# A change to a kernel

A Trainium2 kernel in raw Bass. Each change is traced through the code before it is run; then its result is given, and at the end why.

## The inputs

From the reference program:

~~~python
kernel_name = 'mk_seq_postln_d1_jaxref_r8_fe4c9a'
~~~

The reference program's inputs, by name, type and shape:

~~~text
L0_attn_X: float32 [32, 256, 128]
L0_attn_Wq: float32 [2, 8, 128, 16]
L0_attn_Wk: float32 [2, 8, 128, 16]
L0_attn_Wv: float32 [2, 8, 128, 16]
L0_attn_W_G: float32 [2, 128, 128]
L0_attn_W_O: float32 [2, 128, 128]
L0_attn_gn_w: float32 [2, 128]
L0_attn_gn_b: float32 [2, 128]
L0_attn_ln1_w: float32 [2, 128]
L0_attn_ln1_b: float32 [2, 128]
L0_attn_ln2_w: float32 [2, 128]
L0_attn_ln2_b: float32 [2, 128]
L0_attn_ffn_w1: float32 [2, 128, 512]
L0_attn_ffn_b1: float32 [2, 512]
L0_attn_ffn_w2: float32 [2, 512, 128]
L0_attn_ffn_b2: float32 [2, 128]
L0_ffn_ln_g: float32 [128]
L0_ffn_ln_b: float32 [128]
L0_ffn_wq: float32 [128, 128]
L0_ffn_wk: float32 [128, 128]
L0_ffn_wv: float32 [128, 128]
L0_ffn_wo: float32 [128, 128]
L0_ffn_gate_w: float32 [8, 128]
L0_ffn_w1: float32 [8, 128, 512]
L0_ffn_b1: float32 [8, 512]
L0_ffn_w2: float32 [8, 512, 128]
L0_ffn_b2: float32 [8, 128]
~~~

## The kernel

This version passes the check below. Parts that the changes do not touch are left out, as marked.

~~~python
from contextlib import ExitStack
import concourse.bass as bass
from concourse import mybir
F32 = mybir.dt.float32
BF16 = mybir.dt.bfloat16
ALU = mybir.AluOpType
ACT = mybir.ActivationFunctionType
AX = mybir.AxisListType
P = 128
D = 128
FFN = 512
NF = FFN // P
LAYERS = 2
SEQS, L = 32, 256
UNIT = 512
NC = UNIT // P
SPU = UNIT // L
UNITS = SEQS // SPU
# ... lines 19 to 26 stand in the diff
HEADS = SPU * RH
STACK_DMAS = 2 * TERMS
AH, AE = 32, 4
QUADS = 4
TILES = AH // QUADS
SLOT = 8
EXPERTS = 8
VW = 2 * AE
def flat(t):
    return t.rearrange("p a b -> p (a b)")
def layer_norm_stats(nc, dve, src, bn, mv, halves_done, halves_seen, done, count):
    for c in range(NC):
        last = nc.vector.bn_stats(bn[:, c], src[:, c])
    last.then_inc(halves_done, 1)
    dve.wait_ge(halves_done, count)
    dve.sem_inc(halves_seen, 1)
    for c in range(NC):
        last = nc.vector.bn_aggr(mv[:, c], bn[:, c])
    last.then_inc(done, 1)
# ... lines 46 to 50 left out
def normalise(nc, dve, src, dst, mv, rstd, rstd_done, count, done):
    dve.wait_ge(rstd_done, count)
    for c in range(NC):
        last = nc.vector.tensor_scalar(dst[:, c], src[:, c], mv[:, c, 0:1], rstd[:, c:c + 1],
                                       ALU.subtract, ALU.mult)
    last.then_inc(done, 1)
def retention_block(nc, bank, x1_all, X, Wq, Wk, Wv, W_G, W_O, gn_w, gn_b, ln1_w, ln1_b, ln2_w, ln2_b,
                    ffn_w1, ffn_b1, ffn_w2, ffn_b2, c_xpos, c_mask, c_ident):
    x_units = X.rearrange("(n s) (h p) d -> p n (s h) d", s=SPU, p=P)
    with ExitStack() as ctx:
        def sb(name, shape, dt=F32):
            return ctx.enter_context(nc.sbuf_tensor(name, shape, dt))
        def two(name, shape, dt=F32):
            return [sb(f"{name}{u}", shape, dt) for u in range(2)]
        used = []
        def sem(name):
            used.append(nc.alloc_semaphore(name))
            return used[-1]
        def sems(names):
            return [[sem(f"{n}_{u}") for u in range(2)] for n in names.split()]
# ... lines 71 to 99 left out
        part = two("part", [P, 2, PARTS, UNIT], BF16)
# ... lines 101 to 107 left out
        PB = 4
        prob = [[sb(f"prob{u}{i}", [P, 3, P]) for i in range(PB)] for u in range(2)]
# ... lines 110 to 115 left out
        stacks_free = sem("stacks_free")
        loaded, turned_w, padded = sem("weights_loaded"), sem("weights_turned"), sem("v_pad_zeroed")
# ... lines 118 to 124 left out
        part_done = [sems(f"{q}_part0 {q}_part1 {q}_part2") for q in "qk"]
        part_left = sems("q_left k_left")
        stacked, = sems("stacked")
        v_ready, tanh_done, gate_done, gates_done = sems("v_ready tanh_done gate_done gates_done")
# ... lines 129 to 138 left out
        def norm_count(it, l, second=0):
# ... lines 140 to 160 left out
        def _(sp):
            for dst, src in loads:
                with nc.allow_non_contiguous_dma("weights, once"):
                    sp.dma_start(dst, src).then_inc(loaded, 16)
            with sp.Fori(0, TURNS) as it:
# ... lines 166 to 171 left out
                for l in range(LAYERS):
                    n = sp.snap(it * LAYERS + (l + 1))
                    for u in range(2):
                        sp.wait_ge(pv_mm[u], (n - 1) * HEADS)
                        sp.sem_inc(stacks_free, 1)
                        for i, (stack, parts) in enumerate(((q_stack, Q_PART), (k_stack, K_PART))):
                            for p in range(PARTS):
                                sp.wait_ge(part_done[i][p][u], n)
                                for t in range(TERMS):
                                    if parts[t] == p:
                                        sp.dma_start(stack[u][t * RE:(t + 1) * RE], part[u][:, i, p]
                                                     ).then_inc(stacked[u], 16)
# ... lines 184 to 190 left out
        def _(pe):
# ... lines 192 to 215 left out
            with pe.Fori(0, TURNS) as it:
                for l in range(LAYERS):
# ... lines 218 to 238 left out
                    for u in range(2):
                        pe.wait_ge(stacked[u], n * (16 * STACK_DMAS))
                        pe.wait_ge(rotated[1][u], n)
                        pe.wait_ge(v_ready[u], n)
# ... lines 243 to 283 left out
        def _(act):
            act.wait_ge(loaded, all_loaded)
            act.wait_ge(padded, 1)
            with act.Fori(0, TURNS) as it:
                for l in range(LAYERS):
# ... lines 289 to 293 left out
                    for u in range(2):
                        act.wait_ge(stacked[u], (n - 1) * (16 * STACK_DMAS))
                        for i in range(2):
                            act.wait_ge(full[i][u], n)
                            nc.scalar.activation(part[u][:, i, 0], qk[u][:, i], ACT.Copy
                                                 ).then_inc(part_done[i][0][u], 1)
                    for u in range(2):
# ... lines 301 to 305 left out
                        a.then_inc(v_ready[u], 1)
# ... lines 307 to 314 left out
                    for u in range(2):
                        act.wait_ge(pv_mm[u], n * HEADS)
                        nc.scalar.activation(y[u][:], B(u, 1)[:], ACT.Copy).then_inc(y_done[u], 1)
# ... lines 318 to 322 left out
                    for u in range(2):
                        act.wait_ge(z_turn[u], n)
                        nc.scalar.activation(zT[u][:], B(u, 3)[:], ACT.Copy).then_inc(zT_done[u], 1)
# ... lines 326 to 363 left out
        def _(dve):
            dve.wait_ge(loaded, all_loaded)
            for l in range(LAYERS):
                for i in range(2):
                    src = wqk_raw[:, l, i].rearrange("p h e -> p e h")
# ... lines 369 to 378 left out
            with dve.Fori(0, TURNS) as it:
                for l in range(LAYERS):
                    n = it * LAYERS + (l + 1)
                    src = xin if l == 0 else res
# ... lines 383 to 391 left out
                    for u in range(2):
# ... lines 393 to 405 left out
                        for i in range(2):
                            dve.wait_ge(part_done[i][0][u], n)
                            nc.vector.tensor_tensor(qk[u][:, i], qk[u][:, i], part[u][:, i, 0], ALU.subtract
                                                    ).then_inc(part_left[i][u], 1)
                            dve.wait_ge(part_left[i][u], n)
                            nc.vector.tensor_copy(part[u][:, i, 1], qk[u][:, i]).then_inc(part_done[i][1][u], 1)
                            dve.wait_ge(part_done[i][1][u], n)
                            nc.vector.tensor_tensor(part[u][:, i, 2], qk[u][:, i], part[u][:, i, 1], ALU.subtract
                                                    ).then_inc(part_done[i][2][u], 1)
# ... lines 415 to 425 left out
                    for u in range(2):
# ... lines 427 to 430 left out
                        nc.vector.tensor_scalar(g_stat[u][:], g_sum[u][:], 1.0 / RE, None, ALU.mult
# ... lines 432 to 435 left out
                    for u in range(2):
# ... lines 437 to 440 left out
                        nc.vector.tensor_scalar(g_stat[u][:], g_sum[u][:], 1.0 / RE, EPS, ALU.mult, ALU.add
                                                ).then_inc(g_var[u], 1)
                    for u in range(2):
                        dve.wait_ge(g_sd[u], n)
                        nc.vector.reciprocal(g_stat[u][:], g_sum[u][:]).then_inc(g_root[u], 1)
                        dve.wait_ge(g_root[u], n)
                        nc.vector.tensor_tensor(by_head(y[u][:]), by_head(flat(dev[u])), per_head(g_stat[u]), ALU.mult
# ... lines 448 to 450 left out
                        nc.vector.scalar_tensor_tensor(y[u][:], y[u][:], 0.5, flat(gate_w[u]), ALU.mult, ALU.mult
                                                       ).then_inc(g_scaled[u], 1)
                        dve.wait_ge(g_scaled[u], n)
                        nc.vector.scalar_tensor_tensor(flat(dev[u]), flat(gate_b[u]), 0.5, y[u][:], ALU.mult, ALU.add
                                                       ).then_inc(z_done[u], 1)
                    for u in range(2):
                        dve.wait_ge(o_mm[u], n)
                        nc.vector.tensor_tensor(flat(res[u]), B(u, 0)[:], flat(src[u]), ALU.add
# ... lines 459 to 461 left out
                    for u in range(2):
                        normalise(nc, dve, res[u], xh[u], mv[u], rstd[u], n_root[u], norm_count(it, l, 1), n2_done[u])
# ... lines 464 to 470 left out
                    nc.vector.tensor_tensor(resb[u][:], res[u][:], xin[u][:], ALU.add).then_inc(x_summed[u], 1)
                    dve.wait_ge(x_summed[u], it + 1)
                    layer_norm_stats(nc, dve, resb[u], bn[u], mv[u], n_half[u], n_seen[u], n_stat[u], norm_count(it, LAYERS))
# ... lines 474 to 490 stand in the diff
        def two(name, shape, dt=F32):
            return [sb(f"{name}{u}", shape, dt) for u in range(2)]
        sem = nc.alloc_semaphore
# ... lines 494 to 496 left out
        minus_one, zero = sb("minus_one", [P, 2, QUADS, TILES]), sb("zero", [P, 2, QUADS, TILES])
        g_s = sb("g_s", [P, 2])
        wqk_raw = sb("a_wqk_raw", [P, 2, D])
        wqk_p = sb("wqk_p", [P, 2, QUADS, AE, TILES])
        wv_s = sb("a_wv", [P, D])
        wo_p = sb("wo_p", [P, D])
        w1_s, w2_s = two("a_w1", [P, FFN]), two("a_w2", [P, NF, D])
        b1_s, b2_s = two("a_b1", [P, NF]), two("a_b2", [P, D])
        x_ln = sb("x_ln", [P, NC, D])
        bn, mv, var, rstd = sb("a_bn", [P, NC, 6]), sb("a_mv", [P, NC, 2]), sb("a_var", [P, NC]), sb("a_rstd", [P, NC])
        xh = sb("a_xh", [P, NC, D])
# ... lines 508 to 514 stand in the diff
        m_neg, m_left = sb("m_neg", [P, 2, QUADS, TILES]), sb("m_left", [P, 2, QUADS, TILES])
# ... lines 516 to 528 stand in the diff
        x_ln_in, n_half, n_seen, n_stat, n_var, n_root, xh_done = map(sem, (
            "x_ln_in", "an_half", "an_seen", "an_stat", "an_var", "an_root", "xh_done"))
        x_turn, hT_done = sem("x_turn"), sem("hT_done")
# ... lines 532 to 538 stand in the diff
        m_neg_done, m_part0, m_left_done, m_part1, m_part2, m_turn, mT_done, m_in = map(sem, (
            "m_neg_done", "m_part0", "m_left_done", "m_part1", "m_part2", "m_turn", "mT_done", "m_in"))
        sums_inv, att_done, o_mm, x_res_in, o_done, o_turn, oT_done = map(sem, (
            "sums_inv", "att_done", "ao_mm", "x_res_in", "o_done", "o_turn", "oT_done"))
        w_in, f1_mm, gelu, f2_mm, x_b2_done, y_sum = map(sem, (
            "w_in", "af1_mm", "a_gelu", "af2_mm", "x_b2_done", "y_sum"))
        n2_half, n2_seen, n2_stat, n2_var, n2_root, y_ready, stored, sp_seen = map(sem, (
            "n2_half", "n2_seen", "n2_stat", "n2_var", "n2_root", "y_ready", "stored", "sp_seen"))
        W_DMAS = 4
        def wait(eng, s, n):
            if not isinstance(n, int) or n > 0:
                eng.wait_ge(s, n)
        def chunk(t, c):
# ... lines 552 to 557 stand in the diff
        loads = [(ident[:], c_ident), (wqk_raw[:, 0], wq), (wqk_raw[:, 1], wk), (wv_s[:], wv),
                 (g_s[:, 0:1], ln_g.rearrange("(p a) -> p a", a=1)), (g_s[:, 1:2], ln_b.rearrange("(p a) -> p a", a=1))]
        wo_rows = wo.rearrange("(t j d) n -> j d t n", j=QUADS, d=AE)
        for j in range(QUADS):
            for d in range(AE):
                r = (j * AE + d) * TILES
                loads.append((wo_p[r:r + TILES], wo_rows[j, d]))
# ... lines 565 to 567 left out
        def _(sp):
            for dst, src in loads:
                with nc.allow_non_contiguous_dma("weights, once"):
                    sp.dma_start(dst, src).then_inc(loaded, 16)
            def load_x_ln(p):
                p, n = sp.snap(p), sp.snap(p * 1)
                wait(sp, xh_done, n)
                sp.dma_start(x_ln[:].unsqueeze(1), x1_all[:, bass.ds(p, 1)]).then_inc(x_ln_in, 16)
            def load_x_res(p):
                p, n = sp.snap(p), sp.snap(p * 1)
                wait(sp, o_done, n)
                sp.sem_inc(sp_seen, 1)
                wait(sp, x_b2_done, n)
                sp.dma_start(x_res[:].unsqueeze(1), x1_all[:, bass.ds(p, 1)]).then_inc(x_res_in, 16)
            def load_expert(p, e, u):
                e = sp.snap(e)
                if u == 1 or not isinstance(p, int):
                    wait(sp, f2_mm, p - 1)
                    sp.sem_inc(sp_seen, 1)
                    wait(sp, x_b2_done, p - 1)
                    sp.sem_inc(sp_seen, 1)
                with nc.allow_non_contiguous_dma("bias by feature"):
                    sp.dma_start(w1_s[u][:].unsqueeze(1), w1.rearrange("e p n -> p e n")[:, bass.ds(e, 1)]
                                 ).then_inc(w_in, 16)
                    sp.dma_start(w2_s[u][:].unsqueeze(1), w2.rearrange("e (f p) n -> p e f n", p=P)[:, bass.ds(e, 1)]
                                 ).then_inc(w_in, 16)
                    sp.dma_start(b1_s[u][:].unsqueeze(1), b1.rearrange("e (f p) -> p e f", p=P)[:, bass.ds(e, 1)]
# ... lines 595 to 618 stand in the diff
                sp.sem_inc(sp_seen, 1)
                wait(sp, pv_out, (h + 1) * (TILES // 2))
# ... lines 621 to 631 stand in the diff
                        g = MAX_AT[k]
# ... lines 633 to 649 stand in the diff
                            spread_parts(it * 2 + 2 + u, u)
                    if k == F2_AT[0] + 3:
# ... lines 652 to 654 left out
            load_x_ln(0)
            load_expert(0, 0, 0)
# ... lines 657 to 663 stand in the diff
            sp.wait_ge(stored, 16 * UNITS)
        @block.tensor
        def _(pe):
            pe.wait_ge(loaded, all_loaded)
            pe.wait_ge(ready_dve, 1)
            pe.wait_ge(ready_pool, 1)
# ... lines 670 to 676 stand in the diff
            def prep_qk(p, i):
                wait(pe, hT_done, p + 1)
                if i == 1:
                    wait(pe, part_left[0], p + 1)
                nc.tensor.matmul(PREP[:], wqk_p[:, i].rearrange("p j d t -> p (j d t)"), hT[:], start=True, stop=True
                                 ).then_inc(qk_mm[i], 1)
            def prep_v(p):
                wait(pe, part_left[1], p + 1)
                for c in range(NC):
                    t = nc.tensor.matmul(chunk(PREP, c), chunk(hT, c), wv_s[:], start=True, stop=True)
# ... lines 687 to 692 stand in the diff
            def a_fill(it, a, f):
# ... lines 694 to 705 stand in the diff
                u, s, t = where(T)
# ... lines 707 to 719 stand in the diff
                wait(pe, b_exp, (n + 1) * FILLS)
                if T % 2 == 0:
                    wait(pe, pv_out, it * (SLOTS // 2) + T // 2)
                if t == 0 and s == 0:
                    wait(pe, v_ready, it * 2 + (T // PAIR_TILES + 1))
                for k in range(2):
                    for j in range(QUADS):
                        m = nc.tensor.matmul(PV_BANK[32 * j:32 * j + VW, (T % 2) * L:(T % 2 + 1) * L],
                                             v_ones[u][:, 2 * s + k, QUADS * t + j], prob[T % 2][:, k, j],
                                             start=(k == 0), stop=(k == 1), skip_group_check=True)
                m.then_inc(pv_mm, 1)
            def project(p):
                wait(pe, att_done, p * 2 + 2)
                wait(pe, y_sum, p)
                for c in range(NC):
                    t = nc.tensor.matmul(chunk(TAIL, c), chunk(att, c), wo_p[:], start=True, stop=True)
                t.then_inc(o_mm, 1)
            def turn_o(p):
                wait(pe, o_done, p + 1)
# ... lines 739 to 748 stand in the diff
                nc.tensor.matmul((PREP, TAIL)[f % 2][:], w1_s[u][:, f * P:(f + 1) * P], oT[:], start=True, stop=True
                                 ).then_inc(f1_mm, 1)
            def expert_out(p, u):
                wait(pe, gelu, (p + 1) * NF)
                for c in range(NC):
                    for f in range(NF):
                        t = nc.tensor.matmul(chunk(TAIL, c), chunk(hidden[:, f], c), w2_s[u][:, f],
                                             start=(f == 0), stop=(f == NF - 1))
                t.then_inc(f2_mm, 1)
            def slots(it, last):
                for k in range(SLOTS):
                    T, a = FIRST + k, FIRST + LEAD + k
                    for f in range(FILLS):
                        for u in range(2):
                            p = it * 2 + 2 + u
# ... lines 764 to 778 stand in the diff
                                project(p)
# ... lines 780 to 799 stand in the diff
                        if not (last and a >= SLOTS):
                            a_fill(it, a, f)
                        if f == 1 and not (last and T > SLOTS):
                            times_v(it, T - 1)
                    for u in range(2):
                        if k == F2_AT[u]:
                            expert_out(it * 2 + u, u)
            for p in range(2):
                prep_turn(p)
                prep_qk(p, 0)
# ... lines 810 to 818 stand in the diff
                    a_fill(0, T + LEAD, f)
                    if f == 1 and T >= 1:
# ... lines 821 to 825 left out
        def _(act):
# ... lines 827 to 829 left out
            def scale_hT(p):
                wait(act, x_turn, p + 1)
                nc.scalar.activation(hT[:], PREP[:], ACT.Identity, scale=g_s[:, 0:1], bias=g_s[:, 1:2]
# ... lines 833 to 839 stand in the diff
                wait(act, part_left[i], p + 1)
                nc.scalar.activation(part[:, i, 1], left[:], ACT.Copy).then_inc(part_done[i][1], 1)
            def keep_v(p, u):
                wait(act, v_mm, p + 1)
                wait(act, pv_mm, (p - 1) * PAIR_TILES)
                nc.scalar.activation(v_ones[u][:, :, :, 0:AE], PREP[:].rearrange("p (c h d) -> p c h d", c=NC, d=AE),
                                     ACT.Copy).then_inc(v_ready, 1)
            def keep_max(h):
                wait(act, m_in, h * (16 * QUADS))
                wait(act, m_turn, h + 1)
                nc.scalar.activation(mT[:], PREP[:, 0:L], ACT.Copy).then_inc(mT_done, 1)
            def exp(it, T, f):
                n = T * FILLS + f
                wait(act, b_mm, it * (SLOTS * FILLS) + (n + 1))
# ... lines 854 to 867 stand in the diff
                wait(act, f1_mm, p * NF)
                nc.scalar.activation(oT[:], TAIL[:], ACT.Copy).then_inc(oT_done, 1)
            def gelus(p, u):
                wait(act, f2_mm, p)
                for f in range(NF):
                    wait(act, f1_mm, p * NF + (f + 1))
                    nc.scalar.activation(hidden[:, f], (PREP, TAIL)[f % 2][:], ACT.Gelu, bias=b1_s[u][:, f:f + 1]
                                         ).then_inc(gelu, 1)
            def slots(it, last):
                for k in range(SLOTS):
                    T = FIRST + k
                    for u in range(2):
                        p = it * 2 + 2 + u
                        if not last:
                            if k == TURN_AT[u]:
                                scale_hT(p)
                            for i, at in enumerate((Q_AT, K_AT)):
                                if k == at[u]:
                                    first_part(p, i)
                            if k == V_AT[u]:
                                keep_v(p, u)
                        if k == OT_AT[u]:
                            keep_oT(it * 2 + u)
                        if k == F1_AT[u]:
                            gelus(it * 2 + u, u)
                    if k in MAX_AT and not (last and MAX_AT[k] > 3):
                        keep_max(it * 4 + MAX_AT[k])
                    for f in range(FILLS):
                        if not (last and T >= SLOTS):
                            exp(it, T, f)
                        if f == 1:
                            for u in range(2):
                                for i, at in enumerate((Q_AT, K_AT)):
                                    if k == at[u] and not last:
                                        second_part(it * 2 + 2 + u, i)
                        if f == 2 and T % 2 == 0 and not (last and T > SLOTS):
                            keep_pv(it, T - 1)
            for p in range(2):
                scale_hT(p)
                for i in range(2):
                    first_part(p, i)
# ... lines 909 to 916 stand in the diff
                    if f == 2 and T >= 1 and T % 2 == 0:
                        keep_pv(0, T - 1)
# ... lines 919 to 922 left out
        def _(pool):
# ... lines 924 to 934 left out
            def third_part(p, i):
                wait(pool, part_done[i][1], p + 1)
                nc.gpsimd.tensor_tensor(part[:, i, 2], left[:], part[:, i, 1], ALU.subtract
                                        ).then_inc(part_done[i][2], 1)
            def split_max(h, par):
                def parts(c):
                    return m_part[:, :, 0:PARTS * QUADS * TILES].rearrange(
                        "p q (j c t) -> p q j c t", j=QUADS, c=PARTS)[:, :, :, c]
                src = mx[par][:].rearrange("p q t j -> p q j t")
                wait(pool, a_max, (h + 1) * (TILES * FILLS))
                nc.gpsimd.tensor_tensor(m_neg[:], src, minus_one[:], ALU.mult).then_inc(m_neg_done, 1)
                wait(pool, m_turn, h)
                nc.gpsimd.tensor_tensor(parts(0), src, minus_one[:], ALU.mult).then_inc(m_part0, 1)
                wait(pool, m_neg_done, h + 1)
                wait(pool, m_part0, h + 1)
                nc.gpsimd.tensor_tensor(m_left[:], m_neg[:], parts(0), ALU.subtract).then_inc(m_left_done, 1)
                wait(pool, m_left_done, h + 1)
                nc.gpsimd.tensor_tensor(parts(1), m_left[:], zero[:], ALU.add).then_inc(m_part1, 1)
                wait(pool, m_part1, h + 1)
                nc.gpsimd.tensor_tensor(parts(2), m_left[:], parts(1), ALU.subtract).then_inc(m_part2, 1)
            def add_b2(p, u):
# ... lines 956 to 958 left out
                nc.gpsimd.tensor_tensor(x_b2[:], x_res[:], b2_s[u][:].unsqueeze(1).to_broadcast([P, NC, D]), ALU.add
                                        ).then_inc(x_b2_done, 1)
            def out_root(p):
                inverse_root(nc, pool, mv2, var2, rstd2, eps, minus_half, n2_stat, n2_var, n2_root, p + 1)
            def slots(it, last):
                for k in range(SLOTS):
                    if k in MAX_AT and not (last and MAX_AT[k] > 3):
                        split_max(it * 4 + MAX_AT[k], MAX_AT[k] % 2)
                    for u in range(2):
                        if not last:
                            p = it * 2 + 2 + u
                            if k == LN_AT[u]:
                                norm_root(p)
                            for i, at in enumerate((Q_AT, K_AT)):
                                if k == at[u]:
                                    third_part(p, i)
                        if k == O_AT[u] - 1:
                            add_b2(it * 2 + u, u)
                        if k == F2_AT[u]:
                            out_root(it * 2 + u)
            for p in range(2):
# ... lines 980 to 986 stand in the diff
        @block.vector
        def _(dve):
            dve.wait_ge(loaded, all_loaded)
            for u in range(2):
                nc.vector.memset(q_bd[u][:], 0.0)
                nc.vector.memset(k_dense[u][QROWS:P], 1.0)
            nc.vector.memset(PV_BANK[:], 0.0)
            nc.vector.tensor_copy(ident_bf[:], ident[:])
            for i in range(2):
                t = nc.vector.tensor_copy(wqk_p[:, i], wqk_raw[:, i].rearrange("p (t j d) -> p j d t", j=QUADS, d=AE))
# ... lines 997 to 1002 left out
            def norm_apply(p):
                wait(dve, x_turn, p)
                normalise(nc, dve, x_ln, xh, mv, rstd, n_root, p + 1, xh_done)
            def take_first_part(p, i):
                if i == 0:
                    wait(dve, part_done[1][2], p)
                else:
                    wait(dve, part_done[0][2], p + 1)
                wait(dve, part_done[i][0], p + 1)
                nc.vector.tensor_tensor(left[:], PREP[:], part[:, i, 0], ALU.subtract).then_inc(part_left[i], 1)
            def maxima(it, a, f):
                u, s, t = where(a)
                n = (it * SLOTS + a) * FILLS + f
                if t == 0 and f == 0:
                    wait(dve, m_left_done, it * 4 + (a // TILES - 1))
                wait(dve, a_mm, n + 1)
                q, j = f // 2, 2 * (f % 2)
                nc.vector.tensor_reduce(mx[s][:, q, t, j:j + 2], A_BANK[f % 2][:].rearrange("p (j k) -> p j k", j=2),
                                        AX.X, ALU.max).then_inc(a_max, 1)
            def attend_half(it, g):
# ... lines 1023 to 1032 stand in the diff
                wait(dve, o_turn, p)
                nc.vector.tensor_tensor(flat(o_s), TAIL[:], flat(x_res), ALU.add).then_inc(o_done, 1)
# ... lines 1035 to 1047 stand in the diff
                    for f in range(FILLS):
                        if not (last and a >= SLOTS):
                            maxima(it, a, f)
                        for u in range(2):
                            p = it * 2 + 2 + u
                            if not last:
                                if (k, f) == (LN_AT[u], 0):
                                    norm_stats(p)
                                if (k, f) == (LN_AT[u] + 1, 0):
                                    norm_apply(p)
                                for i, at in enumerate((Q_AT, K_AT)):
                                    if (k, f) == (at[u], 1):
                                        take_first_part(p, i)
                            p = it * 2 + u
                            if (k, f) == (O_AT[u], 1):
                                add_residual(p)
                            if (k, f) == (F2_AT[u], 3):
                                add_expert(p)
                            if k == F2_AT[u] + (1 - u) and f == 3:
                                finish(p)
                        if f == 3 and k in ATT_AT:
                            g = ATT_AT[k]
                            attend_half(it, g)
            for p in range(2):
                norm_stats(p)
                norm_apply(p)
                for i in range(2):
                    take_first_part(p, i)
            for T in range(-LEAD, FIRST):
                for f in range(FILLS):
                    maxima(0, T + LEAD, f)
# ... lines 1079 to 1081 left out
def build(nc, out, attn_in, ffn_in, c_xpos, c_mask, c_ident):
    with ExitStack() as ctx:
        bank = [ctx.enter_context(nc.psum_tensor(f"bank{i}", [P, 512], F32)) for i in range(8)]
        x1_all = ctx.enter_context(nc.sbuf_tensor("x1_all", [P, UNITS, NC, D], F32))
# ... lines 1086 to 1092 stand in the diff
    base = ((np.arange(0, RE, 2, dtype=np.float32) + np.float32(0.4 * RE)) / np.float32(1.4 * RE)).astype(np.float64)
    scale = base[None, :] ** (pos / np.float32(512.0)).astype(np.float64)[:, None]
    half = RE // 2
# ... lines 1096 to 1099 left out
    decay = np.exp(log_gamma[:, None] * (np.arange(L) - L // 2)[None, :])
    out = np.zeros((4, RE, RH, L))
# ... lines 1102 to 1105 left out
    xpos = out.reshape(4, P, L).transpose(1, 0, 2).astype(np.float32)
    mask = (np.arange(P)[:, None] <= np.arange(P)[None, :]).astype(np.float32)
    return {"c_xpos": np.ascontiguousarray(xpos), "c_mask": mask, "c_ident": np.eye(P, dtype=np.float32)}
_A = ["X", "Wq", "Wk", "Wv", "W_G", "W_O", "gn_w", "gn_b", "ln1_w", "ln1_b", "ln2_w", "ln2_b",
      "ffn_w1", "ffn_b1", "ffn_w2", "ffn_b2"]
_F = ["ln_g", "ln_b", "wq", "wk", "wv", "wo", "w1", "b1", "w2", "b2"]
def kernel(**inputs):
# ... lines 1113 to 1120 left out
    for k, v in arrays.items():
        args[k] = nc.dram_tensor(k, v.shape, mybir.dt.from_np(v.dtype), kind="ExternalInput").ap()
    out = nc.dram_tensor("out_0_dram", (SEQS, L, D), F32, kind="ExternalOutput").ap()
    build(nc, out, [args[f"in_L0_attn_{s}"] for s in _A], [args[f"in_L0_ffn_{s}"] for s in _F],
          args["c_xpos"], args["c_mask"], args["c_ident"])
    r = _run(nc, [arrays], core_ids=[0])
    return r.results[0]["out_0_dram"]
~~~

## The check

Each version is built for the chip and then run in the instruction-level simulator with its race detector on. The run must end, and the outputs must be finite and agree with the reference within bounds. A version can fail by a data race, a semaphore race, a deadlock, NaN or inf, wrong values, a read of memory that it has not written, or a refusal by the build. The simulator fills memory that was never written with NaN and refuses most reads of bytes that still belong to an earlier tile. The race detector takes semaphore waits and drains, with what follows from them, as order. Queue order serves between TensorE's matmuls and transposes, except in the row-tile case below; on another engine it does not order a compute instruction's write after an earlier compute instruction's read, whatever the distance. It also counts as data races, when nothing orders them, two engines on one PSUM bank and 32-partition quadrant, reads included; two matmuls from different row tiles of one tiling mode into one bank and quadrant; and two Pool instructions in which different Q7 cores both read or both write the same 16 partitions, the cores being counted from each operand's start partition. A wait on an engine's compute instruction covers its earlier compute instructions. Most reads of SBUF or PSUM bytes last written under another tensor's name are refused, padding included.

## Change 1, to the kernel above

~~~diff
--- before.py
+++ after.py
@@ -19,8 +19,8 @@
 TURNS = UNITS // 2
 EPS = 1e-5
 PARTS = 3
-Q_PART = (0, 0, 1, 1, 0, 2)
-K_PART = (0, 1, 0, 1, 2, 0)
+Q_PART = (0, 0, 0, 1, 1, 2)
+K_PART = (0, 1, 2, 0, 1, 0)
 TERMS = len(Q_PART)
 RH, RE = 8, 16
 RROWS = TERMS * RE
@@ -474,17 +474,18 @@
                 for u in range(2):
                     normalise(nc, dve, resb[u], xh[u], mv[u], rstd[u], n_root[u], norm_count(it, LAYERS), x1_ready[u])
     return used
-def attention_block(nc, bank, x1_all, out, ln_g, ln_b, wq, wk, wv, wo, w1, b1, w2, b2, c_ident):
+def attention_block(nc, bank, x1_all, terms, out, ln_g, ln_b, wq, wk, wv, wo, w1, b1, w2, b2, c_ident):
     out_units = out.rearrange("(n s) (h p) d -> p n (s h) d", s=SPU, p=P)
     SLOTS = 2 * SPU * TILES
-    FIRST, LEAD = 6, 10
+    FIRST, LEAD = 10, 10
     FILLS = 4
     PAIR_TILES = SPU * TILES
     QROWS = AE * TERMS * QUADS
-    LN_AT, TURN_AT, Q_AT, K_AT, V_AT, PARTS_AT = (3, 18), (5, 20), (6, 21), (7, 22), (11, 27), (10, 26)
-    O_AT, OT_AT, F1_AT, F2_AT = (13, 29), (14, 30), (15, 31), (16, 31)
-    MAX_AT = {0: 1, 8: 2, 16: 3, 24: 4}
-    ATT_AT = {3: 0, 11: 1, 19: 2, 27: 3}
+    LN_AT, TURN_AT, Q_AT, K_AT, V_AT, PARTS_AT = (2, 17), (3, 19), (5, 21), (6, 22), (8, 24), (7, 23)
+    O_AT, OT_AT, F1_AT, F2_AT = (10, 26), (11, 27), (13, 29), (14, 30)
+    MAX_AT = {4: 2, 12: 3, 20: 4, 28: 5}
+    ATT_AT = {0: 0, 7: 1, 15: 2, 23: 3}
+    SPREAD_WRITES, SPREAD_READS = 6, 2 * QUADS
     with ExitStack() as ctx:
         def sb(name, shape, dt=F32):
             return ctx.enter_context(nc.sbuf_tensor(name, shape, dt))
@@ -508,7 +509,7 @@
         hT = sb("a_hT", [P, UNIT])
         left = sb("left", [P, UNIT])
         part = sb("a_part", [P, 2, PARTS, UNIT], BF16)
-        q_bd = two("q_bd", [P, TILES, QUADS, UNIT], BF16)
+        q_bd = two("q_bd", [P, QUADS, TILES, UNIT], BF16)
         k_dense = two("k_dense", [P, TILES, UNIT], BF16)
         v_ones = two("v_ones", [P, NC, AH, VW])
         mx = two("mx", [P, 2, TILES, QUADS])
@@ -516,13 +517,13 @@
         m_part = sb("m_part", [P, 2, P], BF16)
         mT = sb("mT", [P, L], BF16)
         prob = two("a_prob", [P, 2, QUADS, L])
-        pv_s = sb("pv_s", [P, TILES, L])
+        pv_s = two("pv_s", [P, TILES, L])
         att_n, att_d = sb("att_n", [P, UNIT]), sb("att_d", [P, UNIT])
-        att_r, att = sb("att_r", [P, UNIT]), sb("att", [P, UNIT])
+        att = sb("att", [P, UNIT])
         x_res, x_b2 = sb("x_res", [P, NC, D]), sb("x_b2", [P, NC, D])
         o_s, oT = sb("o_s", [P, NC, D]), sb("oT", [P, UNIT])
         hidden = sb("a_hidden", [P, NF, UNIT])
-        y_s, y_out = sb("y_s", [P, NC, D]), sb("y_out", [P, NC, D])
+        y_s = sb("y_s", [P, NC, D])
         bn2, mv2, var2, rstd2 = (sb("a_bn2", [P, NC, 6]), sb("a_mv2", [P, NC, 2]), sb("a_var2", [P, NC]),
                                  sb("a_rstd2", [P, NC]))
         loaded, ready_dve, ready_pool = sem("a_loaded"), sem("a_ready_dve"), sem("a_ready_pool")
@@ -532,7 +533,7 @@
         qk_mm = [sem("aq_mm"), sem("ak_mm")]
         part_done = [[sem(f"a{q}_part{i}") for i in range(PARTS)] for q in "qk"]
         part_left = [sem("aq_left"), sem("ak_left")]
-        parts_free, stacked = sem("parts_free"), sem("a_stacked")
+        terms_out, stacked = sem("terms_out"), sem("a_stacked")
         v_mm, v_ready = sem("av_mm"), sem("av_ready")
         a_mm, a_max, b_mm, b_exp, pv_mm, pv_out, pv_moved = map(sem, (
             "a_mm", "a_max", "b_mm", "b_exp", "apv_mm", "pv_out", "pv_moved"))
@@ -552,6 +553,8 @@
             return t[:, c * P:(c + 1) * P]
         def where(T):
             return (T // PAIR_TILES) % 2, (T // TILES) % SPU, T % TILES
+        def b_bank(n):
+            return (n - FIRST * FILLS) % 3
         A_BANK = bank[0:2]
         B_BANK = bank[2:5]
         PV_BANK, PREP, TAIL = bank[5], bank[6], bank[7]
@@ -595,24 +598,32 @@
                                  ).then_inc(w_in, 16)
                     sp.dma_start(b2_s[u][:], b2[bass.ds(e, 1)].to_broadcast([P, D])).then_inc(w_in, 16)
             def spread_parts(p, u):
-                n = p + 1
+                wait(sp, stacked, p * (16 * SPREAD_READS))
+                sp.sem_inc(sp_seen, 1)
+                for part_of, i in ((Q_PART, 0), (K_PART, 1)):
+                    for c0, c1 in ((0, 3), (3, 5), (5, 6)):
+                        for q in range(part_of[c0], part_of[c1 - 1] + 1):
+                            wait(sp, part_done[i][q], p + 1)
+                            if q < part_of[c1 - 1]:
+                                sp.sem_inc(sp_seen, 1)
+                        dst = terms[i, c0:c1].rearrange("c r n -> r c n")
+                        if i == 0:
+                            src = part[:, 0, part_of[c0]].unsqueeze(1).to_broadcast([P, c1 - c0, UNIT])
+                        else:
+                            src = part[:, 1, 0:c1 - c0]
+                        sp.dma_start(dst, src).then_inc(terms_out, 16)
                 wait(sp, b_mm, (p - 1) * (PAIR_TILES * FILLS))
-                sp.sem_inc(parts_free, 1)
-                for i, parts in ((1, K_PART), (0, Q_PART)):
-                    for c in sorted(range(TERMS), key=lambda c: parts[c]):
-                        wait(sp, part_done[i][parts[c]], n)
-                        if i == 1:
-                            sp.dma_start(k_dense[u][c:QROWS:TERMS], part[:, 1, parts[c]]).then_inc(stacked, 16)
-                        else:
-                            for j in range(QUADS):
-                                r = QROWS // QUADS
-                                sp.dma_start(q_bd[u][r * j + c:r * (j + 1):TERMS, :, j],
-                                             part[32 * j:32 * (j + 1), 0, parts[c]]).then_inc(stacked, 16)
+                sp.sem_inc(sp_seen, 1)
+                wait(sp, terms_out, (p + 1) * (16 * SPREAD_WRITES))
+                r = QROWS // QUADS
+                for j in range(QUADS):
+                    for i, dst in ((1, k_dense[u][r * j:r * (j + 1)]), (0, q_bd[u][r * j:r * (j + 1), j])):
+                        sp.dma_start(dst, terms[i, :, 32 * j:32 * (j + 1)]).then_inc(stacked, 16)
             def spread_max(h, u, s):
                 wait(sp, mT_done, h + 1)
                 sp.sem_inc(sp_seen, 1)
                 for j in range(QUADS):
-                    sp.dma_start(q_bd[u][QROWS + PARTS * j:QROWS + PARTS * (j + 1), :, j, s * L:(s + 1) * L],
+                    sp.dma_start(q_bd[u][QROWS + PARTS * j:QROWS + PARTS * (j + 1), j, :, s * L:(s + 1) * L],
                                  mT[j * PARTS * TILES:(j + 1) * PARTS * TILES]).then_inc(m_in, 16)
             def collect(h, s):
                 wait(sp, att_done, h if s == 0 else h - 1)
@@ -621,11 +632,11 @@
                 for j in range(QUADS):
                     for k, dst in enumerate((att_n, att_d)):
                         sp.dma_start(dst[32 * j:32 * (j + 1), s * L:(s + 1) * L],
-                                     pv_s[32 * j + AE * k:32 * j + AE * (k + 1)]).then_inc(pv_moved, 16)
+                                     pv_s[s][32 * j + AE * k:32 * j + AE * (k + 1)]).then_inc(pv_moved, 16)
             def store(p):
                 p, n = sp.snap(p), sp.snap(p + 1)
                 wait(sp, y_ready, n)
-                sp.dma_start(out_units[:, bass.ds(p, 1)], y_out[:].unsqueeze(1)).then_inc(stored, 16)
+                sp.dma_start(out_units[:, bass.ds(p, 1)], y_s[:].unsqueeze(1)).then_inc(stored, 16)
             def slots(it, last):
                 for k in range(SLOTS):
                     if k in MAX_AT and not (last and MAX_AT[k] > 3):
@@ -633,17 +644,17 @@
                         spread_max(it * 4 + g, (g // 2) % 2, g % 2)
                     if k in ATT_AT:
                         collect(it * 4 + ATT_AT[k], ATT_AT[k] % 2)
-                    if k == 1 and not last:
+                    if k == 0 and not last:
                         load_x_ln(it * 2 + 2)
-                    if k == 16 and not last:
+                    if k == 15 and not last:
                         load_x_ln(it * 2 + 3)
-                    if k == 4:
+                    if k == 1:
+                        load_expert(it * 2 + 1, (it * 2 + 1) % EXPERTS, 1)
+                    if k == 6:
                         load_x_res(it * 2)
-                    if k == 20:
+                    if k == 21:
                         load_x_res(it * 2 + 1)
-                    if k == 4:
-                        load_expert(it * 2 + 1, (it * 2 + 1) % EXPERTS, 1)
-                    if k == 24 and not last:
+                    if k == 17 and not last:
                         load_expert(it * 2 + 2, (it * 2 + 2) % EXPERTS, 0)
                     for u in range(2):
                         if k == PARTS_AT[u] and not last:
@@ -657,7 +668,8 @@
             spread_parts(0, 0)
             load_x_ln(1)
             spread_parts(1, 1)
-            spread_max(0, 0, 0)
+            for h in range(2):
+                spread_max(h, 0, h)
             with sp.Fori(0, TURNS - 1) as it:
                 slots(it, False)
             slots(TURNS - 1, True)
@@ -670,7 +682,6 @@
             def prep_turn(p):
                 wait(pe, xh_done, p + 1)
                 wait(pe, v_ready, p)
-                wait(pe, mT_done, 1 if isinstance(p, int) and p == 2 else 0)
                 for c in range(NC):
                     t = nc.tensor.transpose(chunk(PREP, c), xh[:, c], ident[:])
                 t.then_inc(x_turn, 1)
@@ -687,6 +698,7 @@
                 t.then_inc(v_mm, 1)
             def turn_max(h):
                 wait(pe, m_part2, h + 1)
+                wait(pe, mT_done, h)
                 for q in range(2):
                     t = nc.tensor.matmul(chunk(PREP, q), m_part[:, q], ident_bf[:], start=True, stop=True)
                 t.then_inc(m_turn, 1)
@@ -694,12 +706,12 @@
                 u, s, t = where(a)
                 n = (it * SLOTS + a) * FILLS + f
                 if f == 0 and t == 0 and s == 0:
-                    wait(pe, stacked, (it * 2 + (a // PAIR_TILES + 1)) * (16 * TERMS * (1 + QUADS)))
+                    wait(pe, stacked, (it * 2 + (a // PAIR_TILES + 1)) * (16 * SPREAD_READS))
                 wait(pe, a_max, n - 1)
                 for i in range(2):
                     j = 2 * (f % 2) + i
                     q0 = s * L + (f // 2) * P
-                    m = nc.tensor.matmul(A_BANK[f % 2][:, i * L:(i + 1) * L], q_bd[u][0:QROWS, t, j, q0:q0 + P],
+                    m = nc.tensor.matmul(A_BANK[f % 2][:, i * L:(i + 1) * L], q_bd[u][0:QROWS, j, t, q0:q0 + P],
                                          k_dense[u][0:QROWS, t, s * L:(s + 1) * L], start=True, stop=True)
                 m.then_inc(a_mm, 1)
             def b_fill(it, T, f):
@@ -707,13 +719,12 @@
                 n = T * FILLS + f
                 if f == 0 and t == 0:
                     wait(pe, m_in, (it * 4 + (T // TILES + 1)) * (16 * QUADS))
-                prev = n - 2 if n >= FIRST * FILLS + 3 else min(n, FIRST * FILLS)
-                if n < 24:
-                    prev = n - 2
+                first = FIRST * FILLS
+                prev = first if first <= n < first + 3 else n - 2
                 wait(pe, b_exp, it * (SLOTS * FILLS) + prev)
                 j, k0 = 2 * (f % 2), s * L + (f // 2) * P
-                nc.tensor.matmul(B_BANK[n % 3][:], k_dense[u][:, t, k0:k0 + P],
-                                 q_bd[u][:, t, j:j + 2, s * L:(s + 1) * L], start=True, stop=True).then_inc(b_mm, 1)
+                nc.tensor.matmul(B_BANK[b_bank(n)][:], k_dense[u][:, t, k0:k0 + P],
+                                 q_bd[u][:, j:j + 2, t, s * L:(s + 1) * L], start=True, stop=True).then_inc(b_mm, 1)
             def times_v(it, T):
                 u, s, t = where(T)
                 n = it * SLOTS + T
@@ -739,10 +750,10 @@
                 for c in range(NC):
                     t = nc.tensor.transpose(chunk(TAIL, c), o_s[:, c], ident[:])
                 t.then_inc(o_turn, 1)
-            def expert_in(p, u, f, bank_read, n_read):
+            def expert_in(p, u, f, halves):
                 if f == 0:
                     wait(pe, w_in, (p + 1) * (16 * W_DMAS))
-                    wait(pe, bank_read, n_read)
+                    wait(pe, mT_done, halves)
                 wait(pe, oT_done, p + 1)
                 if f >= 2:
                     wait(pe, gelu, p * NF + (f - 1))
@@ -764,15 +775,13 @@
                             if f == 0 and not last:
                                 if k == TURN_AT[u]:
                                     wait(pe, mT_done, it * 4 + (2, 4)[u])
-                                    if u == 1:
-                                        wait(pe, gelu, it * (2 * NF) + 3)
                                     prep_turn(p)
                                 if k == Q_AT[u]:
+                                    wait(pe, mT_done, it * 4 + (3, 5)[u])
                                     prep_qk(p, 0)
                                 if k == K_AT[u]:
                                     prep_qk(p, 1)
                                 if k == V_AT[u]:
-                                    wait(pe, mT_done, it * 4 + (3, 5)[u])
                                     prep_v(p)
                             p = it * 2 + u
                             if f == 0 and k == O_AT[u]:
@@ -780,20 +789,12 @@
                             if f == 0 and k == OT_AT[u]:
                                 turn_o(p)
                             if k == F1_AT[u]:
-                                if last:
-                                    expert_in(p, u, f, mT_done, it * 4 + (3, 4)[u])
-                                else:
-                                    expert_in(p, u, f, v_ready, it * 2 + 3 + u)
+                                expert_in(p, u, f, it * 4 + (4, 4 if last else 6)[u])
                         if f == 0 and k in MAX_AT and not (last and MAX_AT[k] > 3):
-                            if k == 0:
-                                wait(pe, gelu, it * (2 * NF))
-                                wait(pe, mT_done, it * 4 + 1)
-                            if k == 8 and not last:
-                                wait(pe, part_left[1], it * 2 + 3)
-                            if k == 16:
-                                wait(pe, gelu, it * (2 * NF) + 3)
-                            if k == 24:
-                                wait(pe, part_left[1], it * 2 + 4)
+                            if k in (4, 20) and not last:
+                                wait(pe, hT_done, it * 2 + (3 if k == 4 else 4))
+                            if k in (12, 28) and not last:
+                                wait(pe, v_ready, it * 2 + (3 if k == 12 else 4))
                             turn_max(it * 4 + MAX_AT[k])
                         if not (last and T >= SLOTS):
                             b_fill(it, T, f)
@@ -810,9 +811,9 @@
                 prep_qk(p, 1)
                 prep_v(p)
             for T in range(-LEAD, FIRST):
-                if T + LEAD == TILES:
+                if T in (-2, 6):
                     wait(pe, v_ready, 2)
-                    turn_max(0)
+                    turn_max((T + 2) // TILES)
                 for f in range(FILLS):
                     if T >= 0:
                         b_fill(0, T, f)
@@ -833,7 +834,7 @@
                                      ).then_inc(hT_done, 1)
             def first_part(p, i):
                 if i == 0:
-                    wait(act, stacked, p * (16 * TERMS * (1 + QUADS)))
+                    wait(act, terms_out, p * (16 * SPREAD_WRITES))
                 wait(act, qk_mm[i], p + 1)
                 nc.scalar.activation(part[:, i, 0], PREP[:], ACT.Copy).then_inc(part_done[i][0], 1)
             def second_part(p, i):
@@ -854,14 +855,14 @@
                 if f == 0:
                     wait(act, pv_mm, it * SLOTS + (T - 1))
                 j = 2 * (f % 2)
-                nc.scalar.activation(prob[T % 2][:, f // 2, j:j + 2].rearrange("p j q -> p (j q)"), B_BANK[n % 3][:],
+                nc.scalar.activation(prob[T % 2][:, f // 2, j:j + 2].rearrange("p j q -> p (j q)"), B_BANK[b_bank(n)][:],
                                      ACT.Exp, scale=AE ** -0.5).then_inc(b_exp, 1)
             def keep_pv(it, T):
                 t = T % TILES
                 if t == 1:
-                    wait(act, pv_moved, (it * 4 + T // TILES) * (16 * 2 * QUADS))
+                    wait(act, pv_moved, (it * 4 + (T // TILES - 1)) * (16 * 2 * QUADS))
                 wait(act, pv_mm, it * SLOTS + (T + 1))
-                nc.scalar.activation(pv_s[:, t - 1:t + 1].rearrange("p t q -> p (t q)"), PV_BANK[:], ACT.Copy
+                nc.scalar.activation(pv_s[T // TILES % 2][:, t - 1:t + 1].rearrange("p t q -> p (t q)"), PV_BANK[:], ACT.Copy
                                      ).then_inc(pv_out, 1)
             def keep_oT(p):
                 wait(act, o_turn, p + 1)
@@ -909,8 +910,8 @@
                     second_part(p, i)
                 keep_v(p, p)
             for T in range(-LEAD, FIRST):
-                if T + LEAD == TILES:
-                    keep_max(0)
+                if T in (-2, 6):
+                    keep_max((T + 2) // TILES)
                 for f in range(FILLS):
                     if T >= 0:
                         exp(0, T, f)
@@ -980,7 +981,8 @@
                 norm_root(p)
                 for i in range(2):
                     third_part(p, i)
-            split_max(0, 0)
+            for h in range(2):
+                split_max(h, h)
             with pool.Fori(0, TURNS - 1) as it:
                 slots(it, False)
             slots(TURNS - 1, True)
@@ -1023,10 +1025,10 @@
                 s, h, p = g % 2, it * 4 + g, it * 2 + g // 2
                 c = slice(s * L, (s + 1) * L)
                 wait(dve, pv_moved, (h + 1) * (16 * 2 * QUADS))
-                nc.vector.reciprocal(att_r[:, c], att_d[:, c]).then_inc(sums_inv, 1)
+                nc.vector.reciprocal(att_d[:, c], att_d[:, c]).then_inc(sums_inv, 1)
                 wait(dve, sums_inv, h + 1)
                 wait(dve, o_mm, p)
-                nc.vector.tensor_tensor(att[:, c], att_n[:, c], att_r[:, c], ALU.mult).then_inc(att_done, 1)
+                nc.vector.tensor_tensor(att[:, c], att_n[:, c], att_d[:, c], ALU.mult).then_inc(att_done, 1)
             def add_residual(p):
                 wait(dve, o_mm, p + 1)
                 wait(dve, x_res_in, (p + 1) * 16)
@@ -1035,13 +1037,12 @@
             def add_expert(p):
                 wait(dve, f2_mm, p + 1)
                 wait(dve, x_b2_done, p + 1)
-                wait(dve, y_ready, p)
+                wait(dve, stored, p * 16)
                 nc.vector.tensor_tensor(flat(y_s), TAIL[:], flat(x_b2), ALU.add).then_inc(y_sum, 1)
                 wait(dve, y_sum, p + 1)
                 layer_norm_stats(nc, dve, y_s, bn2, mv2, n2_half, n2_seen, n2_stat, p + 1)
             def finish(p):
-                wait(dve, stored, p * 16)
-                normalise(nc, dve, y_s, y_out, mv2, rstd2, n2_root, p + 1, y_ready)
+                normalise(nc, dve, y_s, y_s, mv2, rstd2, n2_root, p + 1, y_ready)
             def slots(it, last):
                 for k in range(SLOTS):
                     a = FIRST + LEAD + k
@@ -1086,7 +1087,8 @@
         used = retention_block(nc, bank, x1_all, *attn_in, c_xpos, c_mask, c_ident)
         nc.clear_and_free_semaphores(used)
         nc.all_engine_barrier()
-        attention_block(nc, bank, x1_all, out, *ffn_in, c_ident)
+        terms = nc.dram_tensor("terms", [2, TERMS, P, UNIT], BF16, kind="Internal").ap()
+        attention_block(nc, bank, x1_all, terms, out, *ffn_in, c_ident)
 def constants():
     import numpy as np
     pos = np.arange(L, dtype=np.float32)
~~~

### Trace

1. The hunks in order.
- Q_PART/K_PART: permuted.
- Attention schedule: FIRST 6→10, new LN_AT, TURN_AT, MAX_AT and the rest, plus SPREAD_WRITES and SPREAD_READS.
- `q_bd`: axes QUADS and TILES swapped.
- `pv_s`: two buffers. `att_r` and `y_out` go.
- `parts_free` becomes `terms_out`; `b_bank` is new.
- `spread_parts`: goes through DRAM `terms`, 6 writes then 8 reads.
- `spread_max`, `collect`: re-indexed; `store` now reads `y_s`. SP load slots move, and a second prologue `spread_max` is added.
- PE: waits on `mT_done`, `gelu`, `v_ready` and `hT_done` are rearranged around PREP; `stacked` counts and B banks change.
- ACT: `terms_out` wait, `b_bank`, `pv_s` pair, `keep_max` at T -2 and 6.
- Pool: `split_max` for two halves.
- DVE: reciprocal in place, `stored` wait moved, `normalise` in place on `y_s`.
- `build`: declares `terms`.

2. Term pairs. Old (q,k): 00,01,10,11,02,20. New: 00,01,02,10,11,20. It is the same set, so the product is the same sum in another order. The retention block loops over `parts[t] == p` and still issues 12 DMAs per unit and layer.

3. Does the DRAM path place rows alike for q and k? Q groups c 0..2, 3..4 and 5 take parts 0, 1 and 2. K groups take `part[:, 1, 0:3]`, `0:2` and `0:1`, giving 0,1,2,0,1,0 = K_PART. Reads: `terms[i, :, 32j:32j+32]` flattens to (c, d, t, n) = 6·4·8·512. The destination is 24 partitions × 8 × 512, so the partition is 24j+4c+d for both. Both sides hold 98304 elements, and every `terms` row is written before `wait(sp, terms_out, (p + 1) * 96)` passes. Rewriting `terms` waits on `stacked` p*128, which is every earlier read. `first_part(p, 0)` waits on `terms_out` p*96, which covers the DMA reads of `part`. Overwriting `q_bd[u]` waits on `b_mm` (p-1)*64, that is units through p-2. Counts agree.

4. B banks: does the rotation survive the loop edge? Prologue n = 0..39 uses prev = n-2, enough for reuse at distance 3. Loop n = 40..42 waits for 40 + it*128, everything earlier. n = 43 waits for 41, which frees bank 0 of n = 40. The last, n = 167, is followed by a full wait at the next 40. Closed.

5. `pv_s`: half h writes `pv_s[h%2]` after `pv_moved` ≥ (h-1)*128, that is halves through h-2, the last user of that buffer. T up to 41 gives h = 5, buffer 1. Closed by that wait.

6. PREP, with the removed `gelu` waits. At k=3 the bank was last used by `expert_in` at k=29 of the previous trip; `expert_out` at k=30 waited on `gelu` it*8 on PE. At k=19, `expert_out` at k=14 did the same. `turn_max` at k=4 waits on `hT_done` 2it+3, `prep_qk` at k=5 on `mT_done` 4it+3, `turn_max` at k=12 on `v_ready` 2it+3, and `expert_in` at k=13 on `mT_done` 4it+4. The second half of the trip has the same chain with 4it+4, +5 and +6. No unordered bank access appears.

7. Max rows: prologue `turn_max(0)` at T=-2, `turn_max(1)` at T=6; `b_fill` T=0 and T=8 wait on `m_in` 64 and 128. In the loop, T=16 (k=6) needs h=2, sent at k=4; T=32 (k=22) needs h=4, sent at k=20. In time.

8. Do the new slots for layer norm and its transpose meet in the right order across DVE and PE? New values are LN_AT = (2, 17) and TURN_AT = (3, 19). DVE runs `norm_apply(p)` at `(k, f) == (LN_AT[u] + 1, 0)`: for u=0 that is k=3, f=0. PE runs `prep_turn(p)` at f=0, `k == TURN_AT[u]`: also k=3. The old pair was 4 against 5, so this is the first time both sit in one slot. For u=1 they are 18 against 19, a slot apart.

9. Run trip it=0, k=3, f=0. PE has issued A fills for a = 0..19 in the prologue (80) and a = 20..22 in k = 0..2 (12), so `a_mm` can reach 92. At k=3 PE meets `wait(pe, xh_done, p + 1)` with p = 2, value 3. Only `normalise(... xh_done)` in `norm_apply` raises `xh_done`; the prologue gave 2. PE's own `a_fill(it, 23, 0)` stands below it, after `b_fill`, in the same f pass.

10. DVE at k=3, f=0: the loop body begins with `maxima(it, a, f)`, a = 10+10+3 = 23. Here n = 23*4 = 92, and `wait(dve, a_mm, n + 1)` asks for 93. `norm_apply(2)` comes only after it. So DVE needs the 93rd A fill before it can raise `xh_done` to 3, while PE needs `xh_done` 3 before it issues the 93rd A fill. Could another increment meet either wait? `a_mm` rises once per `a_fill`, only on PE. Each engine's stream is taken in order, and PE's reordering, as the Trainium skill's TensorE page says, only pulls LDWEIGHTS ahead. Nothing breaks the cycle.

11. Does anything stop the run earlier? SP k=0 `load_x_ln(2)` waits for `xh_done` 2, met. DVE k=2 `norm_stats(2)` and Pool `norm_root` at k=2 can proceed. `load_expert(1, 1, 1)` at k=1 has its `f2_mm` and `x_b2_done` counts at 0. PE k=0..2 has only fills and `times_v`. The run reaches k=3.

12. The remaining places: `y_s` in place is guarded by `wait(dve, stored, p * 16)` before its next write, and `store` waits on `y_ready`. `att_d` in place is read after `sums_inv`. SBUF grows by 8 KiB for `pv_s`, less 4 KiB for `att_r` and `y_out`; the total cannot be formed from printed lines.

13. Weighing: no race or wrong value was found in the traced lines; a space refusal is only a possibility. The PE/DVE cycle at trip 0, k=3 is independent of timing and certain. The forecast is that the run stops there with both engines waiting.

Verdict before the run: it deadlocks (chance of passing: 3 in 100).

### Result

The version deadlocked.

~~~text
DeadlockException: Deadlock detected!
simulate(): machine quiescent with 8 timeline(s) still parked — deadlock:
  Core 0: PE waits for DVE, DVE waits for PE.
  The program has branches, so an instruction said to be still to come may never run.
  Core 0: PE is stuck at I-3163 (RegisterAlu, just before kernel.py:686): xh_done (Sem109) is 2 and must be >= 3. DVE I-7130 (TensorScalarPtr, kernel.py:54) would add 1, but comes 6 instructions after I-7122, where DVE is stuck; 1 more instruction would add to it.
  Core 0: DVE is stuck at I-7122 (TensorReduce, kernel.py:1022): a_mm (Sem126) is 92 and must be >= 93. PE I-3010 (Matmult, kernel.py:714) adds 1 on each pass of its loop, and PE is stuck in that loop at I-3163; 175 more instructions would add to it.
  Core 0: ACT is stuck at I-5636 (Activation, kernel.py:833): x_turn (Sem110) is 2 and must be >= 3. PE I-3168 (Matmult, kernel.py:686) would add 1, but comes 4 instructions after I-3163, where PE is stuck; 1 more instruction would add to it.
  Core 0: PL is stuck at I-6663 (TensorTensor, kernel.py:946): a_max (Sem127) is 92 and must be >= 96. DVE I-7034 (TensorReduce, kernel.py:1022) adds 1 on each pass of its loop, and DVE is stuck in that loop at I-7122; 175 more instructions would add to it.
  Core 0: SP is stuck at I-2250 (EventSemaphore, just before kernel.py:626): mT_done (Sem139) is 2 and must be >= 3. ACT I-5662 (Activation, kernel.py:851) would add 1, but comes 12 instructions aft
~~~

## Trying a fix

Steps 9 and 10 hold: PE stuck on `xh_done` 2 of 3, DVE on `a_mm` 92 of 93. `TURN_AT[0]` set it off, equal to `LN_AT[0] + 1`. The transpose needs a later slot; 4 supplies it and keeps `MAX_AT` and `Q_AT`. The second entries already differ.

~~~diff
--- before.py
+++ after.py
@@ -482,5 +482,5 @@
     PAIR_TILES = SPU * TILES
     QROWS = AE * TERMS * QUADS
-    LN_AT, TURN_AT, Q_AT, K_AT, V_AT, PARTS_AT = (2, 17), (3, 19), (5, 21), (6, 22), (8, 24), (7, 23)
+    LN_AT, TURN_AT, Q_AT, K_AT, V_AT, PARTS_AT = (2, 17), (4, 19), (5, 21), (6, 22), (8, 24), (7, 23)
     O_AT, OT_AT, F1_AT, F2_AT = (10, 26), (11, 27), (13, 29), (14, 30)
     MAX_AT = {4: 2, 12: 3, 20: 4, 28: 5}
~~~

PE now issues the four A fills of k=3 before it asks for `xh_done` 3, so DVE can pass 93 and run `norm_apply(2)`. At k=4 both PE and ACT take the transpose before the maxima: `turn_max(2)` follows `hT_done` 3, and `prep_qk` at k=5 still waits for `mT_done` 3. No count or space changes. The risk is a later fault that the early stop hid, perhaps around the left-out store of the second unit. Chance of passing: 80 in 100.

The patched version failed with a semaphore race.

~~~text
SemaphoreRace: SP (I-2528) increments semaphore 132:pv_moved from 3968 to 3984 and is not ordered after DVE (I-7959)'s wait for it >= 3968, which can be met by SP (I-2511) (incremented it to 3856), SP (I-2512) (incremented it to 3872), SP (I-2513) (incremented it to 3888), SP (I-2514) (incremented it to 3904), SP (I-2515) (incremented it to 3920), SP (I-2516) (incremented it to 3936), SP (I-2517) (incremented it to 3952), SP (I-2518) (incremented it to 3968) and also by SP (I-2512) (incremented it to 3872), SP (I-2513) (incremented it to 3888), SP (I-2514) (incremented it to 3904), SP (I-2515) (incremented it to 3920), SP (I-2516) (incremented it to 3936), SP (I-2517) (incremented it to 3952), SP (I-2518) (incremented it to 3968) and this update: on hardware the wait may pass after either.
~~~

### A second try, on top of the first

The first fault is gone; one it hid now shows. `pv_moved` gains 128 per half, so the DVE wait for 3968 is `attend_half` for h=30, and 3968 to 3984 is the first DMA of `collect` for h=31. With s=1, `collect` waits only for `att_done` 30, which covers attends through h=29. Before change 1, `keep_pv` of h=31 waited for `pv_moved` 3968, and `pv_out` 128 carried that to SP. With two `pv_s` buffers it waits for 3840. In the last trip the k=20 max and k=17 load are skipped, `finish` at k=15 precedes `attend_half`, and no A fill remains, so nothing else orders it. A repair must place `collect` after the previous attend: wait for `att_done` h in both parities. That keeps both buffers.

~~~diff
--- before.py
+++ after.py
@@ -627,5 +627,5 @@
                                  mT[j * PARTS * TILES:(j + 1) * PARTS * TILES]).then_inc(m_in, 16)
             def collect(h, s):
-                wait(sp, att_done, h if s == 0 else h - 1)
+                wait(sp, att_done, h)
                 sp.sem_inc(sp_seen, 1)
                 wait(sp, pv_out, (h + 1) * (TILES // 2))
~~~

`att_done` h comes after DVE's wait for h*128, so every increment of `collect(h)` is now ordered behind it and behind the increments that ACT's older wait counts. The new waits can be met: `attend_half` at k=0 and k=15 precedes `collect` at k=7 and k=23, and needs only the previous unit's `o_mm`. No buffer or count changes. What remains is a fault late in the last trip or in left-out store lines. Chance of passing: 88 in 100.

The patched version passed the check.

The runs confirm that the slot move ends the deadlock and that waiting for `att_done` h ends the race; the patched version was not run on a chip. Both cure their faults. Given up: a slot between the first transpose and `Q_AT`, and the odd half's copies before the previous attend. `attend_half` "needs only the previous unit's `o_mm`" is false: it waits on `pv_moved` too. "Nothing else orders it" leans on the left-out store lines. "A repair must place `collect` after the previous attend" is stricter than the rule: a wait by SP for `pv_moved` h*128 before the first copy would order the new increments after the counted ones, and that is enough. "No buffer or count changes" holds for the increments only: the count awaited for the odd half rises from h-1 to h.

## Why change 1 failed

Each stream meets its waits in program order, as the code shows. The Trainium skill's TensorE page allows only LDWEIGHTS to be pulled ahead, so a chip would hang too (not run). The old slots put the transpose one after the normalise.

For the second fault, an increment that a wait did not count must be ordered after that wait, or after the increments it counted. `keep_pv` gave that order while `pv_s` was single.

The trace in hindsight. The forecast was right, and steps 8 to 10 decided it.

The first result settles step 11: nothing stopped the run before k=3. It left steps 2 to 7 and 12 unproved. The patched version's pass bears out their counts only with the two repairs in place.

Step 5's "T up to 41 gives h=5, buffer 1" is false: `keep_pv` is called with `T - 1` for even `T` only, so its last tile in a trip is 39, in the trip's half 4, buffer 0. Half 5 starts with tile 9 of the next trip. The forecast did not rest on it.

One place went untested in the trace. Step 5 checked ACT's buffer reuse but not who else relied on the wait it relaxed: `wait(sp, att_done, h if s == 0 else h - 1)` in `collect`. That line had been safe because `keep_pv` waited for every earlier half. Step 13's "no race or wrong value was found" holds of what was traced, but a race was there, behind the deadlock.

To carry over. When slot constants of hand-interleaved engine loops move, list each producer and consumer pair that now shares a slot, and check on both engines which wait stands first inside that slot, with the counts of the first loop trip. When a second buffer relaxes a wait, look for other engines that took their order from it, above all in the last trip, where much of the other traffic is skipped.
